# A change to a kernel

A Trainium2 kernel in raw Bass. Each change is traced through the code before it is run; then its result is given, and at the end why.

## The inputs

From the reference program:

~~~python
kernel_name = 'mk_adaln_d2_jaxref_r8_6ab921'
~~~

The reference program's inputs, by name, type and shape:

~~~text
L0_attn_x: float32 [8, 512, 128]
L0_attn_Wp: float32 [128, 32]
L0_attn_bp: float32 [32]
L0_attn_Wo: float32 [32, 128]
L0_attn_bo: float32 [128]
L0_attn_log_neg_lambdas: float32 [2, 16]
L0_attn_B_param: float32 [2, 16]
L0_attn_C_param: float32 [2, 16, 16]
L0_attn_ln_gamma: float32 [128]
L0_attn_ln_beta: float32 [128]
L0_ffn_w1_w: float32 [512, 128]
L0_ffn_w1_s: float32 [512]
L0_ffn_w2_w: float32 [512, 128]
L0_ffn_w2_s: float32 [512]
L0_ffn_h1_w: float32 [512, 512]
L0_ffn_h1_s: float32 [512]
L0_ffn_h2_w: float32 [512, 512]
L0_ffn_h2_s: float32 [512]
L0_ffn_w3_w: float32 [128, 512]
L0_ffn_w3_s: float32 [128]
L0_c: float32 [8, 128]
L0_wmod: float32 [128, 768]
L1_attn_Wq: float32 [128, 1024]
L1_attn_Wk: float32 [128, 1024]
L1_attn_Wv: float32 [128, 256]
L1_attn_Wo: float32 [256, 128]
L1_attn_Wg: float32 [128, 8]
L1_attn_bg: float32 [8]
L1_attn_Wog: float32 [128, 256]
L1_ffn_W1: float32 [128, 512]
L1_ffn_b1: float32 [512]
L1_ffn_A1: float32 [3, 128, 8]
L1_ffn_B1: float32 [3, 8, 512]
L1_ffn_R1: float32 [128, 3]
L1_ffn_W2: float32 [512, 128]
L1_ffn_b2: float32 [128]
L1_ffn_A2: float32 [3, 512, 8]
L1_ffn_B2: float32 [3, 8, 128]
L1_ffn_R2: float32 [512, 3]
L1_c: float32 [8, 128]
L1_wmod: float32 [128, 768]
~~~

## The kernel

This version passes the check below. Parts that the changes do not touch are left out, as marked.

~~~python
from contextlib import ExitStack
import concourse.bass as bass
from concourse import mybir
F32 = mybir.dt.float32
F32R = mybir.dt.float32r
I32 = mybir.dt.int32
I16 = mybir.dt.int16
ACT = mybir.ActivationFunctionType
ALU = mybir.AluOpType
AX_X = mybir.AxisListType.X
P = 128
B = 8
S = 512
T = S // P
D = 128
SD = 32
NH = 8
DV = 32
HV = NH * DV
# ... lines 20 to 23 left out
ER = E * R
AR = ER + E
DK = 128
C = P // 2
NC = S // C
Q = S // 2
LN_EPS = 1e-5
GATE_NORM = 16.0
GLO = 32
W1, W2, H1, H2, W3 = 0, 512, 1024, 3072, 5120
WCOLS = 5632
VO, F1 = 0, 512
VCOLS = 1024
C_IDENT = 0
C_WP = C_IDENT + P
C_SCALE = C_WP + SD
C_GAMMA = C_SCALE + 4 * KH
C_BETA, C_W3S, C_BO, COLS = C_GAMMA + 1, C_GAMMA + 2, C_GAMMA + 3, C_GAMMA + 4
R_B, R_BP, R_LAM, R_C = 0, 1, 2, 3
R_WO = R_C + 2 * SD
ROWS = R_WO + D
L_WO = 0
L_AR1 = L_WO + 2 * D
L_WAR2 = L_AR1 + AR
L_BG = L_WAR2 + KH * (D + AR)
L1COLS = L_BG + 1
SA, CA, GA, SB, CB, GB = range(6)
def build(nc, d, out):
    with ExitStack() as ctx:
# ... lines 53 to 60 stand in the diff
        r["neg_half"] = sb("neg_half", [P, T])
        r["mod"] = sb("mod", [P, 2, 4, B])
        r["gain_ffn0"] = sb("gain_ffn0", [P, B])
        r["l1"] = sb("l1", [P, L1COLS])
        r["wo"] = r["l1"][:, L_WO:L_WO + 2 * D].rearrange("p (q n) -> p q n", q=2)
        r["ar1"] = r["l1"][:, L_AR1:L_AR1 + AR]
        r["war2"] = r["l1"][:, L_WAR2:L_BG].rearrange("p (k n) -> p k n", k=KH)
        r["gate_bias"] = sb("gate_bias", [P, 1])
        r["wg"] = sb("wg", [P, GLO])
        r["cut"], r["start"] = [sb(f"cut{n}", [P, P]) for n in range(2)], sb("start", [P, P])
        r["ahead"], r["cut_saved"] = ctx.enter_context(nc.semaphore("ahead")), ctx.enter_context(nc.semaphore("first_cut_saved"))
        r["ones"] = sb("ones", [P, P])
        with ExitStack() as layer0:
            def sb0(name, shape):
                return layer0.enter_context(nc.sbuf_tensor(name, shape, F32))
            r["gain_attn0"], r["bias_attn0"] = sb0("gain_attn0", [P, B, D]), sb0("bias_attn0", [P, B, D])
            r["ssm_u"] = sb0("ssm_u", [2 * SD, S])
            for name, shape in (("out", [P, T, D]), ("hT", [P, S]), ("state", [P, S]), ("zn", [P, T, D])):
                r[f"ssm_{name}"] = [sb0(f"ssm_{name}{s}", shape) for s in range(2)]
        r["v_hi"] = sb("v_hi", [P, VCOLS], F32R)
        r["v_lo"] = sb("v_lo", [P, VCOLS], F32R)
        r["m_hi"] = sb("m_hi", [P, NH, P], F32R)
        r["m_lo"] = sb("m_lo", [P, NH, P], F32R)
        r["b1s"] = sb("b1s", [3 * GLO, HID], F32R)
        r["b2s"] = sb("b2s", [3 * GLO, D], F32R)
        r["gain_attn1"] = sb("gain_attn1", [P, B, D])
        r["gain_ffn1"] = sb("gain_ffn1", [P, B, D])
        r["h_split"] = [[sb(f"h_{q}{s}", [P, S], F32R) for q in ("hi", "lo")] for s in range(2)]
        r["h_full"] = [sb(f"h_full{s}", [P, S]) for s in range(2)]
        r["norm_out"] = [sb(f"norm_out{s}", [P, S]) for s in range(2)]
        psum = [ctx.enter_context(nc.psum_tensor(f"bank{n}", [P, S], F32)) for n in range(8)]
        with ExitStack() as block0:
            def sb0(name, shape, dt=F32):
                return block0.enter_context(nc.sbuf_tensor(name, shape, dt))
# ... lines 95 to 118 left out
def over(ap, axis, shape):
    return ap.unsqueeze(axis).broadcast_to(shape)
# ... lines 121 to 130 left out
def steps(eng, first, step):
    first()
# ... lines 133 to 141 left out
def norm_buffers(sb, sem, tag, slots):
# ... lines 143 to 149 left out
    } for s in range(slots)]
def norm_moments(dve, r, n, i, tile):
    for t in range(T):
        ins = dve.bn_stats(n["stats"][:, t, :], tile(t))
    ins.then_inc(n["stats_ready"], 1)
    wait_apart(dve, r, n["stats_ready"], i + 1)
    for t in range(T):
        ins = dve.bn_aggr(n["mv"][:, t, :], n["stats"][:, t, :])
    ins.then_inc(n["moments_ready"], 1)
def norm_rstd(pool, r, n, i):
    wait_apart(pool, r, n["moments_ready"], i + 1)
    pool.tensor_scalar(n["var"][:, :], n["mv"][:, :, 1], LN_EPS, None, ALU.add).then_inc(n["var_ready"], 1)
    pool.wait_ge(n["var_ready"], i + 1)
    pool.tensor_tensor(n["rstd"][:, :], n["var"][:, :], r["neg_half"][:, :], ALU.pow).then_inc(n["rstd_ready"], 1)
def norm_apply(dve, n, i, tile):
    dve.wait_ge(n["rstd_ready"], i + 1)
    for t in range(T):
        ins = dve.tensor_scalar(n["out"][:, t, :], tile(t), n["mv"][:, t, 0:1], n["rstd"][:, t:t + 1], ALU.subtract, ALU.mult)
    ins.then_inc(n["ready"], 1)
def flip(pe, bank, src, r):
    for t in range(T):
        ins = pe.transpose(bank[:, t * P:(t + 1) * P], src(t), r["ident"][:, :])
    return ins
def modulate(act, r, dst, bank, layer, kind, b):
# ... lines 174 to 181 stand in the diff
    return mm
def value_mm(pe, ps, r, h, k):
    for t in (2 * k, 2 * k + 1):
        c = slice(t * P, (t + 1) * P)
        o = (t % 2) * HV
        mm = split_mm(pe, ps[:, o:o + HV], [x[:, c] for x in h], (r["v_hi"][:, VO:VO + HV], r["v_lo"][:, VO:VO + HV]), True, True)
    return mm
def cut_gates(act, r, cut, ps):
    ps, bias = by_chunk(ps[:, 0:P]), r["gate_bias"][:, 0:1]
# ... lines 191 to 198 stand in the diff
    CUTS = (0, 1024, 1792, 2560, 3328, 4096, 4864, WCOLS)
    PIECES = len(CUTS) - 1
    PARTS = (0, 1024, 3328, 4864, WCOLS)
    PART = (0, 1, 1, 1, 2, 2, 3)
    SUMS = len(PARTS) - 1
    STRIPS = 2 * SD
    SPREAD = ("gain_attn0", "bias_attn0", "gain_attn1", "gain_ffn1")
    SPREADS = [(0, 0), (1, 0), (0, 1), (1, 1), (2, 0), (2, 1), (3, 0), (3, 1)]
    SOON = [(0, SA), (0, CA), (0, GA)]
    LATER = [(0, SB), (0, CB), (1, SA), (1, CA), (1, SB), (1, CB), (1, GA), (1, GB), (0, GB)]
    TILES = [(s, 0, m) for s in range(SLOTS) for m in range(KH)] + [(s, k, m) for k in (1, 2) for s in range(SLOTS) for m in range(KH)]
    N = len(TILES)
    N0 = SLOTS * KH
    with ExitStack() as ctx:
        def sb(name, shape, dt=F32):
            return ctx.enter_context(nc.sbuf_tensor(name, shape, dt))
        def within(stack):
            return lambda name, shape, dt=F32: stack.enter_context(nc.sbuf_tensor(name, shape, dt))
        sem = ctx.enter_context(Signals(nc))
        slots = range(SLOTS)
        def pair(name, shape, dt=F32, alloc=sb):
            return [alloc(f"{name}{s}", shape, dt) for s in slots]
        gate_mag, gate_sgn, gate_col = sb("gate_mag", [P, 4 * B]), sb("gate_sgn", [P, 4 * B]), sb("gate_col", [P, 4 * B])
# ... lines 222 to 224 left out
        rows = sb("rows", [STRIPS, ROWS])
# ... lines 226 to 235 left out
        ffn_out = [r["h_full"][s][:, :].rearrange("p (t n) -> p t n", t=T) for s in slots]
        hf = pair("ffn_h", [P, S])
        h, gate = r["h_split"], r["norm_out"]
        full = [sb(f"ffn_full{m}", [P, S]) for m in range(4)]
# ... lines 240 to 242 left out
        hid0 = [[sb(f"ffn_g0_{q}{s}", [P, KH, S], F32R) for q in ("hi", "lo")] for s in slots]
        with ExitStack() as early:
            cT, scT, wmod = within(early)("cT", [P, 2, B]), within(early)("scT", [P, 2, B]), within(early)("wmod", [P, 2, 6, D])
        hid1 = [[sb(f"ffn_g1_{q}{s}", [P, KH, S], F32R) for q in ("hi", "lo")] for s in slots]
        hid = [[hid0[s], hid1[s]] for s in slots]
# ... lines 248 to 252 left out
        m_raw = v_raw[:, 0:NH * P]
        b12 = sb("b12", [3 * GLO, HID + D + 1])
        stage = sb("stage", [P, (NH + 2) * P])
# ... lines 256 to 353 left out
        def piece(k):
            return slice(CUTS[k], CUTS[k + 1])
# ... lines 356 to 359 left out
        with nc.Block() as block:
            @block.sync
            def _(sp):
                def load_x(p):
                    src = d["x"][2 * p:2 * p + 2].rearrange("b (t p) n -> p b t n", p=P)
                    sp.dma_start(r["x"][:, 2 * p:2 * p + 2, :, :], src).then_inc(loaded_x[1 + p], 16)
                def load_w(k):
                    at = slice(PARTS[k], PARTS[k + 1])
                    sp.dma_start(w_raw[:, at], d["w_all"][:, at]).then_inc(loaded_w[k], 16)
                sp.dma_start(rows[:, :], d["rows"]).then_inc(loaded_rows, 16)
                sp.dma_start(cT[:, :, :], d["cT"]).then_inc(loaded_cond, 16)
                sp.dma_start(wmod[:, 0, 0:3, :], d["wmod"][:, 0, 0:3, :]).then_inc(loaded_soon, 16)
                sp.dma_start(r["cols"][:, :], d["cols"]).then_inc(loaded_cols, 16)
# ... lines 373 to 376 left out
                sp.dma_start(wmod[:, 0, 3:6, :], d["wmod"][:, 0, 3:6, :]).then_inc(loaded_later, 16)
                sp.dma_start(wmod[:, 1, :, :], d["wmod"][:, 1, :, :]).then_inc(loaded_later, 16)
                load_x(2)
                load_x(3)
                sp.dma_start(r["wg"][:, :], d["wg"]).then_inc(loaded_keep, 16)
                sp.dma_start(r["l1"][:, :], d["l1"]).then_inc(loaded_keep, 16)
                sp.wait_ge(updated, B)
                sp.dma_start(wqT[:, :, :], d["WqT"]).then_inc(loaded_qk, 16)
                sp.dma_start(wkT[:, :, :], d["WkT"]).then_inc(loaded_qk, 16)
                sp.dma_start(v_raw[:, :], d["v_all"]).then_inc(loaded_l1, 16)
                sp.dma_start(b12[:, :], d["B12"]).then_inc(loaded_l1, 16)
                sp.wait_ge(cut_ready, 1)
                save_cut(sp, r, 0, r["cut_saved"])
            @block.vector
            def _(dve):
# ... lines 392 to 416 left out
                def apply(n, b, dst):
                    dve.wait_ge(n["rstd_ready"], b + 1)
                    for t in range(T):
                        ins = dve.tensor_scalar(dst[:, t, :], x_of(b)[:, t, :], n["mv"][:, b, t, 0:1], n["rstd"][:, b, t:t + 1], ALU.subtract, ALU.mult)
# ... lines 421 to 425 left out
                def modulations(k0, k1, ps):
                    src = ps[:, 0:(k1 - k0) * B].rearrange("p (k b) -> p k b", b=B)
                    dst = r["mod"][:, :, :, :].rearrange("p l k b -> p (l k) b")
                    for one in range(2):
                        dve.tensor_scalar(dst[:, k0 + one:k1:2, :], src[:, one:k1 - k0:2, :], float(one), None, ALU.add).then_inc(mod_ready, 1)
                def gates(k0, k1, ps, at):
                    g = ps[:, at * B:(at + k1 - k0) * B]
                    here = slice(k0 * B, k1 * B)
# ... lines 434 to 451 left out
                def scan(p):
# ... lines 453 to 455 left out
                    dve.tensor_tensor_scan(state[p % 2][0:STRIPS, :], lam_col[:, 0:1].broadcast_to([STRIPS, S]), u[:, :], 0.0, ALU.mult, ALU.add).then_inc(scanned, 1)
# ... lines 457 to 468 left out
                def update(b):
                    z = zn[b % 2]
                    dve.wait_ge(znormed, b - 1)
                    dve.tensor_tensor(z[:, :, :], z[:, :, :], over(r["gain_attn0"][:, b, :], 1, [P, T, D]), ALU.mult).then_inc(gained, 1)
# ... lines 473 to 501 left out
                def prepare():
                    for b in slots:
# ... lines 504 to 514 left out
                    dve.tensor_tensor(b_gap[:, :], rows[:, R_BP:R_BP + 1], bank("gap", 0)[0:STRIPS, 0:1], ALU.subtract).then_inc(gap_ready, 1)
                    dve.wait_ge(gap_ready, 1)
                    dve.tensor_tensor(b_bias[:, :], b_gap[:, :], rows[:, R_B:R_B + 1], ALU.mult).then_inc(bias_ready, 1)
                    dve.wait_ge(cleared, 3)
                    for s in slots:
                        at = slice(s * SD, (s + 1) * SD)
# ... lines 521 to 559 left out
                for i in range(PAIRS):
                    e = 2 * i + 2
                    layer0(i)
                    for j in range(N0, N):
# ... lines 564 to 577 left out
                        if i == 3:
# ... lines 579 to 587 left out
                            if j == 16:
                                lo = slice(2 * GLO, 3 * GLO)
# ... lines 590 to 595 left out
            def _(pool):
# ... lines 597 to 603 left out
                def add_bias(b):
# ... lines 605 to 609 left out
                    pool.tensor_tensor(x_of(b), x_of(b), over(r["bias_attn0"][:, b, :], 1, [P, T, D]), ALU.add).then_inc(biased, 1)
                pool.memset(r["neg_half"][:, :], -0.5).then_inc(r["set_up"], 1)
                pool.memset(r["ones"][:, :], 1.0).then_inc(ones_set, 1)
                for s in slots:
# ... lines 614 to 616 left out
                for b in slots:
# ... lines 618 to 642 left out
                for b in slots:
                    rescale_shift(n_att, b)
                for b in slots:
                    pool.wait_ge(att_h_ready, b + 1)
                    pool.tensor_tensor(h[b][1][:, :], r["h_full"][b][:, :], h[b][0][:, :].bitcast(F32), ALU.subtract).then_inc(att_h_low, 1)
                for tile in (*r["cut"], r["start"]):
                    pool.memset(tile[:, :], 0.0).then_inc(blank, 1)
            @block.scalar
            def _(act):
# ... lines 652 to 676 left out
                def bring_u(p):
# ... lines 678 to 680 left out
                    act.activation(u[:, :], bank("u", p)[0:STRIPS, :], ACT.Identity, scale=rows[:, R_B:R_B + 1], bias=b_bias[:, 0:1]).then_inc(u_ready, 1)
                def spread(k):
                    v, half = SPREADS[k]
                    act.wait_ge(mm, full_at("spread", k))
                    dst = r[SPREAD[v]][:, 4 * half:4 * half + 4, :].rearrange("p b n -> p (b n)")
                    act.copy(dst, bank("spread", k)[:, :]).then_inc(spread_ready, 1)
# ... lines 687 to 689 left out
                def sum_piece(k):
                    act.wait_ge(loaded_w[k], 16)
                    at = slice(PARTS[k], PARTS[k + 1])
# ... lines 693 to 726 left out
                def prepare():
                    for b in slots:
                        act.dma_start(r["x"][:, b, :, :], d["x"][b].rearrange("(t p) n -> p t n", p=P)).then_inc(loaded_x[b], 16)
                    act.wait_ge(loaded_rows, 16)
                    act.activation(lam_col[:, :], rows[:, R_LAM:R_LAM + 1], ACT.Sigmoid).then_inc(lam_ready, 1)
# ... lines 732 to 770 left out
                for i in range(PAIRS):
                    e = 2 * i + 2
                    layer0(i)
                    for j in range(N0, N):
# ... lines 775 to 794 left out
                        if i == 3:
# ... lines 796 to 801 left out
                            if j in (11, 12):
# ... lines 803 to 805 left out
                                act.mul(m_raw[:, k * S:(k + 1) * S], bank("qk", k)[:, :], DK ** -0.5).then_inc(m_copied, 1)
# ... lines 807 to 825 left out
                cut_gates(act, r, r["cut"][0], bank("alpha", 0))[0].then_inc(cut_ready, 1)
                bring_y(B - 1)
            @block.tensor
            def _(pe):
# ... lines 830 to 839 left out
                def project(claim, p):
                    ps = claim(pe, "u", p)
                    for s in slots:
# ... lines 843 to 845 left out
                def z(claim, b):
# ... lines 847 to 849 left out
                    for t in range(T):
                        c = slice(t * P, (t + 1) * P)
# ... lines 852 to 854 left out
                def spread(claim, k):
# ... lines 856 to 858 left out
                    for q in range(4):
                        col = spread_col[:, v, 4 * half + q:4 * half + q + 1].broadcast_to([P, P])
                        ins = pe.matmul(ps[:, q * P:(q + 1) * P], col, r["ident"][:, :], start=True, stop=True)
                    ins.then_inc(mm, 1)
                def vectors(claim, at, which):
                    ps = claim(pe, "mod", at)
                    for k, (layer, kind) in enumerate(which):
                        ins = pe.matmul(ps[:, k * B:(k + 1) * B], wmod[:, layer, kind, :], scT[:, layer, :], start=True, stop=True)
# ... lines 867 to 888 left out
                def prepare(claim):
# ... lines 890 to 896 left out
                    pe.matmul(ps[0:STRIPS, 0:D], rows[0:SD, R_C:R_C + STRIPS], rows[0:SD, R_WO:R_WO + D], start=True, stop=True).then_inc(mm, 1)
                    pe.wait_ge(loaded_cols, 16)
                    ps = claim(pe, "gap", 0)
                    for s in slots:
                        ins = pe.matmul(ps[s * SD:(s + 1) * SD, 0:1], r["wp"][:, :], r["cols"][:, C_BO:C_BO + 1], start=True, stop=True)
                    ins.then_inc(mm, 1)
                    for b in slots:
# ... lines 904 to 1027 left out
def attention_lora(nc, r, psum, out_ap):
    SLOTS = 2
# ... lines 1030 to 1033 left out
    GROUPS = 2
    PER = NH // GROUPS
    KEEP = 3
# ... lines 1037 to 1039 left out
    PAIRS = NH // 2
# ... lines 1041 to 1043 left out
    STATE_CHUNKS = (slice(0, 3, 2), slice(1, 4, 2), slice(5, 6), slice(4, 7, 2))
    LINKS = LATE - 1
    with ExitStack() as ctx:
        def sb(name, shape, dt=F32):
            return ctx.enter_context(nc.sbuf_tensor(name, shape, dt))
        sem = ctx.enter_context(Signals(nc))
        slots = range(SLOTS)
        def pair(name, shape, dt=F32):
            return [sb(f"att_{name}{s}", shape, dt) for s in slots]
# ... lines 1053 to 1057 left out
        qT = pair("qT", [P, NH, S])
        v = pair("v", [P, T, HV])
        og = pair("og", [P, 2, S])
        cum = pair("cum", [P, P])
        ends, total = pair("ends", [P, NC, NH]), pair("total", [P, NC, NH])
        wide = pair("wide", [P, 2, S])
        prob = [sb(f"att_prob{m}", [P, PER, Q]) for m in range(KEEP)]
# ... lines 1065 to 1067 left out
        inner, outer = pair("inner", [P, 2, S]), pair("outer", [P, 2, S])
        wo = pair("wo", [P, 2, D])
        eyes = psum[RING]
        stats_ready, moments_ready, var_ready = sem("att_stats_ready"), sem("att_moments_ready"), sem("att_var_ready")
        rstd_ready, neg_ready, shift_ready, normed = sem("att_rstd_ready"), sem("att_neg_ready"), sem("att_shift_ready"), sem("att_normed")
        def flat(ap):
            return ap.rearrange("p a n -> p (a n)")
        def tokens(ap):
            return ap.rearrange("p (t n) -> p t n", t=T)
        out = [tokens(r["norm_out"][0][:, :]), htok[0][:, :, :]]
        hid = [qT[0][:, s * KH:(s + 1) * KH, :] for s in slots]
        zT = [[sb(f"lora_zT{k}{s}", [3 * GLO, S], F32R)[:, :] for s in slots] for k in range(2)]
        stack = [[tokens(flat(home[:, :, :])[:, k * T * 3 * GLO:(k + 1) * T * 3 * GLO]) for home in (wide[0], og[0])] for k in range(2)]
        upd, res = ([tokens(flat(home[:, :, :])[:, s * S:(s + 1) * S]) for s in slots] for home in (v[0], vw[0]))
        SMALL = (1, E, E, 1, 1, E, ER)
        def small(k, s):
            at, views = (2 * k + s) * T * sum(SMALL), []
            for width in SMALL:
                views.append(flat(state[0][:, :, :])[:, at:at + T * width])
                at += T * width
            return [view if width == 1 else tokens(view) for view, width in zip(views, SMALL)]
        top, shifted, expo, den, inv, share, zg = zip(*(zip(*(small(k, s) for s in slots)) for k in range(2)))
        eyes_set = sem("att_eyes_set")
        ring_mm = sem("att_ring_mm")
        h_ready, h_high, h_low = sem("att_h_ready"), sem("att_h_high"), sem("att_h_low")
        q_ready, v_ready, og_ready, htok_ready = sem("att_q_ready"), sem("att_v_ready"), sem("att_og_ready"), sem("att_htok_ready")
        cut_ready, start_ready, cut_saved = sem("att_cut_ready"), sem("att_start_ready"), sem("att_cut_saved")
        cum_ready, cum_saved = sem("att_cum_ready"), sem("att_cum_saved")
        spread_in = [[sem(f"att_spread_in{m}{q}") for q in range(2)] for m in range(KEEP)]
        ends_ready, total_ready, wide_ready = sem("att_ends_ready"), sem("att_total_ready"), sem("att_wide_ready")
        decay_ready, prob_ready, vw_ready = sem("att_decay_ready"), sem("att_prob_ready"), sem("att_vw_ready")
        fresh_ready, state_ready, grown_ready = sem("att_fresh_ready"), sem("att_state_ready"), sem("att_grown_ready")
        inner_ready, outer_ready, summed, gated = sem("att_inner_ready"), sem("att_outer_ready"), sem("att_summed"), sem("att_gated")
        wo_ready, added = sem("att_wo_ready"), sem("att_added")
        def pair_sems(name):
            return [sem(f"lora_{name}{k}") for k in range(2)]
        stack_cleared, stack_set = sem("lora_stack_cleared"), sem("lora_stack_set")
        top_ready, shifted_ready, expo_ready, den_ready = pair_sems("top_ready"), pair_sems("shifted_ready"), pair_sems("expo_ready"), pair_sems("den_ready")
        inv_ready, share_ready, zg_ready, z_high, z_low, zT_ready = pair_sems("inv_ready"), pair_sems("share_ready"), pair_sems("zg_ready"), pair_sems("z_high"), pair_sems("z_low"), pair_sems("zT_ready")
        lora_mm, hid_ready, scaled, res_ready, stored = sem("lora_mm"), sem("lora_hid_ready"), sem("lora_scaled"), sem("lora_res_ready"), pair_sems("stored")
        end_ready = sem("lora_end_ready")
        def step_uses(b):
            n, p = b + 1 < B, b > 0
            uses = [("score", b, 0), ("score", b, 1)] + [("alpha", b + 1, 0)] * n
            uses += [("q", b, k) for k in range(AHEAD, NH)] + [("og", b, 0), ("og", b, 1)]
            uses += [("v", b + 1, 0), ("v", b + 1, 1)] * n
            uses += [("state", b, q) for q in range(4)] + [("score", b, 2), ("score", b, 3), ("inside", b, 0), ("inside", b, 1)]
            uses += [("y", b - 1, 0)] * p
            if n:
                uses += [("q", b + 1, k) for k in range(AHEAD)] + [("inside", b, 2), ("inside", b, 3), ("cross", b, 0)]
                uses += [("total", b + 1, 0), ("flip", b + 2, 0), ("htok", b + 1, 0), ("cross", b, 1)]
            else:
                uses.append(("ranks", 0, 0))
            return uses
        def lora_uses():
            hid_home, early_home = [2, 3], [4, 5]
# ... lines 1124 to 1160 left out
        class Claims:
            def __init__(self):
                self.made = GIVEN
            def __call__(self, pe, *use):
# ... lines 1165 to 1167 left out
                if held:
                    what, b, k = held[-1]
                    signal, count = {
                        "flip": (h_high, b - 1), "alpha": (start_ready, b), "v": (v_ready, 2 * b + k + 1),
                        "q": (q_ready, b * NH + k + 1),
                        "score": (prob_ready, b * PAIRS + k + 1), "og": (og_ready, 2 * b + k + 1),
                        "htok": (htok_ready, b + 1), "total": (total_ready, b + 1),
# ... lines 1175 to 1189 left out
        def by_head(ap):
            return ap.rearrange("p (h n) -> p h n", h=NH)
        def half_of(ap, u):
            return ap.rearrange("p (t u n) -> p t u n", u=2, n=C)[:, :, u, :]
        def half_rows(u):
            return slice(u * C, (u + 1) * C)
        def group(b, k):
            return prob[(b * GROUPS + k // PER) % KEEP]
        with nc.Block() as block:
            @block.vector
            def _(dve):
                def moments(b):
                    s = b % 2
                    if b >= 4:
                        dve.wait_ge(shift_ready, b - 3)
                    for t in range(T):
                        ins = dve.bn_stats(stats[s][:, t, :], x_tile(b, t))
                    ins.then_inc(stats_ready, 1)
                    dve.wait_ge(stats_ready, b - 1)
                    for t in range(T):
                        ins = dve.bn_aggr(mv[s][:, t, :], stats[s][:, t, :])
                    ins.then_inc(moments_ready, 1)
                def cumulate(b):
                    s = b % 2
# ... lines 1214 to 1220 stand in the diff
                    own = over(r["ident"][:, :].rearrange("p (t n) -> p t n", n=GLO)[:, :, 0:NH], 2, [P, T, 2, NH])
# ... lines 1222 to 1228 stand in the diff
                    dve.tensor_tensor_scan(w, w, eyes[:, :], 0.0, ALU.mult, ALU.add).then_inc(decay_ready, 1)
                def weigh(b, j):
                    g, half = j // 2, j % 2
                    if half == 0:
                        dve.wait_ge(decay_ready, b * PAIRS + 2 * (g + 1))
                        dve.wait_ge(vw_ready, b * NH + (g + 1) * PER)
                    dve.wait_ge(ring_mm, full("score", b, j))
                    ps = bank("score", b, j)[:, :].rearrange("p (e n) -> p e n", e=PER)
                    w = group(b, g * PER)[:, :, half * P:(half + 1) * P]
                    dve.tensor_tensor(w, ps, w, ALU.mult).then_inc(prob_ready, 1)
                def states(b):
                    s = b % 2
                    dve.wait_ge(total_ready, b + 1)
                    dve.wait_ge(fresh_ready, 4 * b + 4)
                    for m in range(1, LATE):
                        if m > 1:
                            dve.wait_ge(state_ready, LINKS * b + m - 1)
                        dve.tensor_tensor(by_head(grown[:, :]), by_head(state[s][:, m - 1, :]), over(total[s][:, m, :], 2, [P, NH, DV]), ALU.mult).then_inc(grown_ready, 1)
                        dve.wait_ge(grown_ready, LINKS * b + m)
                        dve.tensor_tensor(state[s][:, m, :], grown[:, :], state[s][:, m, :], ALU.add).then_inc(state_ready, 1)
                        if m == 3 and b:
                            add(b - 1)
                def across(b, q):
# ... lines 1252 to 1258 stand in the diff
                    dve.tensor_tensor(x_of(b), x_of(b), bank("y", b, 0)[:, :], ALU.add).then_inc(added, 1)
                def route(b, k):
                    s = b % 2
                    if b < 2 and k == 0:
                        dve.wait_ge(stack_set, 2 * b + 2)
                    dve.wait_ge(ring_mm, full("e", b, 1) if k else full("down", b, 0))
                    for t0, t1 in SPANS[k]:
                        ins = dve.tensor_reduce(top[k][s][:, t0:t1], gates_of(b, k, t0, t1)[:, :, ER:AR], AX_X, ALU.max)
                    ins.then_inc(top_ready[k], 1)
                    dve.wait_ge(top_ready[k], b + 1)
                    for t0, t1 in SPANS[k]:
                        ins = dve.tensor_tensor(shifted[k][s][:, t0:t1, :], gates_of(b, k, t0, t1)[:, :, ER:AR], over(top[k][s][:, t0:t1], 2, [P, t1 - t0, E]), ALU.subtract)
                    ins.then_inc(shifted_ready[k], 1)
                    dve.wait_ge(expo_ready[k], b + 1)
                    dve.tensor_reduce(den[k][s], expo[k][s], AX_X, ALU.add).then_inc(den_ready[k], 1)
                    dve.wait_ge(den_ready[k], b + 1)
                    dve.reciprocal(inv[k][s], den[k][s]).then_inc(inv_ready[k], 1)
                    dve.wait_ge(inv_ready[k], b + 1)
                    dve.tensor_tensor(share[k][s], expo[k][s], over(inv[k][s], 2, [P, T, E]), ALU.mult).then_inc(share_ready[k], 1)
                    dve.wait_ge(share_ready[k], b + 1)
                    for t0, t1 in SPANS[k]:
                        z = gates_of(b, k, t0, t1)[:, :, 0:ER].rearrange("p t (e n) -> p t e n", e=E)
                        g = zg[k][s][:, t0:t1, :].rearrange("p t (e n) -> p t e n", e=E)
                        ins = dve.tensor_tensor(g, z, over(share[k][s][:, t0:t1, :], 3, [P, t1 - t0, E, R]), ALU.mult)
# ... lines 1283 to 1285 left out
                    dve.tensor_copy(parts[:, :, 0:3:2, 0:ER].bitcast(F32R), over(zg[k][s], 2, [P, T, 2, ER])).then_inc(z_high[k], 1)
                    dve.wait_ge(z_high[k], b + 1)
                    dve.tensor_tensor(parts[:, :, 1, 0:ER], zg[k][s], parts[:, :, 0, 0:ER], ALU.subtract).then_inc(z_low[k], 1)
                def route_end(q):
                    b, k, s = LAST, 1, LAST % 2
                    at, done = slice(2 * q, 2 * q + 2), LAST + 1 + q
# ... lines 1292 to 1295 left out
                    dve.tensor_tensor(shifted[k][s][:, at, :], z[:, :, ER:AR], over(top[k][s][:, at], 2, [P, 2, E]), ALU.subtract).then_inc(shifted_ready[k], 1)
# ... lines 1297 to 1301 left out
                    dve.tensor_tensor(share[k][s][:, at, :], expo[k][s][:, at, :], over(inv[k][s][:, at], 2, [P, 2, E]), ALU.mult).then_inc(share_ready[k], 1)
                    dve.wait_ge(share_ready[k], done)
                    g = zg[k][s][:, at, :]
                    dve.tensor_tensor(g.rearrange("p t (e n) -> p t e n", e=E), z[:, :, 0:ER].rearrange("p t (e n) -> p t e n", e=E), over(share[k][s][:, at, :], 3, [P, 2, E, R]), ALU.mult).then_inc(zg_ready[k], 1)
                    dve.wait_ge(zg_ready[k], done)
                    parts = stack[k][s].rearrange("p t (q n) -> p t q n", q=3)[:, at, :, :]
                    dve.tensor_copy(parts[:, :, 0:3:2, 0:ER].bitcast(F32R), over(g, 2, [P, 2, 2, ER])).then_inc(z_high[k], 1)
                    dve.wait_ge(z_high[k], done)
                    dve.tensor_tensor(parts[:, :, 1, 0:ER], g, parts[:, :, 0, 0:ER], ALU.subtract).then_inc(z_low[k], 1)
                def scale_end(q):
                    s = LAST % 2
                    at = slice(2 * q, 2 * q + 2)
# ... lines 1314 to 1317 left out
                    dve.tensor_tensor(upd[s][:, at, :], y, r["gain_ffn1"][:, LAST:LAST + 1, :].broadcast_to([P, 2, D]), ALU.mult).then_inc(scaled, 1)
# ... lines 1319 to 1323 left out
                def scale(b):
# ... lines 1325 to 1328 left out
                    g = r["gain_ffn1"][:, b:b + 1, :].broadcast_to([P, 2, D])
# ... lines 1330 to 1332 left out
                dve.tensor_tensor(by_chunk(eyes[:, :]), over(r["ident"][:, 0:C], 1, [P, NC, C]), over(r["ident"][:, C:P], 1, [P, NC, C]), ALU.add).then_inc(eyes_set, 1)
# ... lines 1334 to 1375 left out
            def _(pool):
# ... lines 1377 to 1392 left out
                def decay_v(b, k):
# ... lines 1394 to 1397 left out
                    hs = slice(k * DV, (k + 1) * DV)
                    last = by_chunk(group(b, k)[:, k % PER, :])[:, :, C - 1:C]
                    pool.tensor_tensor(vw[s][:, :, hs], v[s][:, :, hs], last.broadcast_to([P, T, DV]), ALU.mult).then_inc(vw_ready, 1)
                def gain(b):
# ... lines 1402 to 1404 left out
                    pool.tensor_tensor(wo[s][:, :, :], r["wo"], over(r["gain_attn1"][:, b, :], 1, [P, 2, D]), ALU.mult).then_inc(wo_ready, 1)
                def join(b):
# ... lines 1407 to 1410 left out
                    pool.tensor_tensor(outer[s][:, :, C:S], outer[s][:, :, C:S], inner[s][:, :, C:S], ALU.add).then_inc(summed, 1)
                    pool.tensor_tensor(outer[s][:, :, 0:C], inner[s][:, :, 0:C], og[s][:, :, 0:C], ALU.mult)
                def gate(b):
                    s = b % 2
                    pool.wait_ge(summed, b + 1)
                    pool.tensor_tensor(outer[s][:, :, C:S], outer[s][:, :, C:S], og[s][:, :, C:S], ALU.mult).then_inc(gated, 1)
# ... lines 1417 to 1434 left out
                for k in range(PER):
                    decay_v(0, k)
                for b in range(B):
                    if SLOTS <= b + 1:
                        low_h(b + 1)
                    for k in range(PER, NH):
                        decay_v(b, k)
                    gain(b)
                    if b:
                        gate(b - 1)
                    if b == LAST:
                        clear_stack(0)
                        clear_stack(1)
                    rescale(b + 2)
                    if b < LAST:
                        for k in range(PER):
                            decay_v(b + 1, k)
                        join(b)
                low_h(B + 1)
                join(LAST)
                rescale(B + 2)
                gate(LAST)
                for b in range(1, B):
                    if b + 1 < B:
                        low_h(B + b + 1)
                    if b + 2 < B:
                        rescale(B + b + 2)
                    finish(b - 1)
                finish(LAST)
            @block.sync
# ... lines 1465 to 1494 stand in the diff
                    save_cum(b)
                    spread_cum(b)
                    if b:
                        spread_cut(b, 1)
                def tokens_out(b, t0, t1):
                    return out_ap[b].rearrange("(t p) n -> p t n", p=P)[:, t0:t1, :]
                for b in range(LAST):
                    sp.wait_ge(res_ready, b + 1)
                    sp.dma_start(tokens_out(b, 0, T), res[b % 2]).then_inc(stored[b % 2], 16)
                sp.wait_ge(res_ready, LAST + 1)
                sp.dma_start(tokens_out(LAST, 0, 2), res[LAST % 2][:, 0:2, :]).then_inc(stored[LAST % 2], 16)
                sp.wait_ge(end_ready, 1)
                sp.dma_start(tokens_out(LAST, 2, T), res[LAST % 2][:, 2:T, :]).then_inc(stored[LAST % 2], 16)
                sp.wait_ge(stored[0], 16 * (B // 2))
                sp.wait_ge(stored[1], 16 * (B // 2 + 1))
            @block.scalar
            def _(act):
                def normalise(b):
                    s = b % 2
                    act.wait_ge(shift_ready, b - 1)
                    if b == B + 1:
                        act.wait_ge(ring_mm, full("state", LAST - 1, 3))
                    elif b > B + 1:
                        act.wait_ge(ring_mm, full("flip", b - 2, 0))
                    elif b > SLOTS:
                        act.wait_ge(ring_mm, full("flip", b - 1, 0))
                    dst = out[s if b >= B else 0]
                    for t in range(T):
                        ins = act.activation(dst[:, t, :], x_tile(b, t), ACT.Identity, scale=rstd[s][:, t:t + 1], bias=shift[s][:, t:t + 1])
                    ins.then_inc(normed, 1)
                def bring_full(b):
                    act.wait_ge(ring_mm, full("flip", b, 0))
                    modulate(act, r, hT[b % 2][:, :], bank("flip", b, 0)[:, :], 1, 2 * (b >= B), b % B).then_inc(h_ready, 1)
                def bring_high(b):
                    modulate(act, r, h[b % 2][0][:, :], bank("flip", b, 0)[:, :], 1, 2 * (b >= B), b % B).then_inc(h_high, 1)
                def bring_h(b):
                    bring_full(b)
                    bring_high(b)
                def exps(b, k):
                    act.wait_ge(shifted_ready[k], b + 1)
                    act.activation(expo[k][b % 2], shifted[k][b % 2], ACT.Exp).then_inc(expo_ready[k], 1)
                def ranks(b, k):
                    act.wait_ge(ring_mm, full("ranks", b, k))
                    act.copy(zT[k][b % 2], bank("ranks", b, k)[0:3 * GLO, :]).then_inc(zT_ready[k], 1)
                def relu(b, m):
                    act.wait_ge(ring_mm, full("hid", b, m))
                    act.activation(hid[b % 2][:, m, :], bank("hid", b, m)[:, :], ACT.Relu).then_inc(hid_ready, 1)
# ... lines 1542 to 1550 stand in the diff
                    first.then_inc(start_ready, 1)
                def values(b):
                    s = b % 2
                    if b >= 2:
                        act.wait_ge(vw_ready, (b - 1) * NH)
                    for k in range(2):
                        if b:
                            act.wait_ge(ring_mm, full("v", b, k))
                        else:
                            act.wait_ge(r["ahead"], k + 1)
                        act.copy(v[s][:, 2 * k:2 * k + 2, :].rearrange("p c n -> p (c n)"), bank("v", b, k)[:, :]).then_inc(v_ready, 1)
                def query(b, k):
                    act.wait_ge(ring_mm, full("q", b, k))
                    act.copy(qT[b % 2][:, k, :], bank("q", b, k)[:, :]).then_inc(q_ready, 1)
                def out_gates(b):
                    s = b % 2
                    if b >= 2:
                        act.wait_ge(gated, b - 1)
                    for q in range(2):
                        act.wait_ge(ring_mm, full("og", b, q))
                        act.activation(og[s][:, q, :], bank("og", b, q)[:, :], ACT.Sigmoid).then_inc(og_ready, 1)
                def keep_total(b):
                    s = b % 2
# ... lines 1574 to 1576 left out
                    act.copy(total[s][:, :, :].rearrange("p c n -> p (c n)"), bank("total", b, 0)[:, 0:NC * NH]).then_inc(total_ready, 1)
# ... lines 1578 to 1586 left out
                def keep_inner(b, g):
                    if b >= 2:
                        act.wait_ge(gated, b - 1)
                    for u in range(2):
                        act.wait_ge(ring_mm, full("inside", b, 2 * g + u))
                        src = bank("inside", b, 2 * g + u)[:, 0:Q].rearrange("p (t n) -> p t n", n=C)
# ... lines 1593 to 1599 left out
                for b in range(LAST):
                    gates(b + 1)
                    for k in range(AHEAD, NH):
# ... lines 1603 to 1614 left out
                for k in range(AHEAD, NH):
# ... lines 1616 to 1652 left out
                for q in range(2):
                    half = slice(2 * q * P, (2 * q + 2) * P)
                    act.wait_ge(ring_mm, full("ranks", LAST, 2 * q + 1))
                    act.copy(zT[1][LAST % 2][:, half], bank("ranks", LAST, 2 * q + 1)[0:3 * GLO, half]).then_inc(zT_ready[1], 1)
            @block.tensor
            def _(pe):
# ... lines 1659 to 1679 left out
                def out_gates(b):
                    for q in range(2):
                        ps = claim(pe, "og", b, q)
                        at = slice(VO + HV + q * P, VO + HV + (q + 1) * P)
# ... lines 1684 to 1687 left out
                def totals(b):
                    pe.wait_ge(ends_ready, b + 1)
                    ps = claim(pe, "total", b, 0)
                    pe.matmul(ps[:, 0:NC * NH], r["ones"][:, :], ends[b % 2][:, :, :].rearrange("p c n -> p (c n)"), start=True, stop=True).then_inc(ring_mm, 1)
                def score(b, j):
                    s, g, half = b % 2, j // 2, j % 2
                    heads = slice(g * PER, (g + 1) * PER)
                    pe.wait_ge(q_ready, b * NH + heads.stop)
                    ps = claim(pe, "score", b, j)[:, :].rearrange("p (e t n) -> p e t n", e=PER, n=C)
                    for t in range(2):
                        for u in range(2):
                            at = (2 * half + t) * P + u * C
                            mm = pe.matmul(ps[half_rows(u), :, t, :], hT[s][:, at:at + C], qT[s][:, heads, at:at + C], start=True, stop=True)
                    mm.then_inc(ring_mm, 1)
                def inside(b, g):
# ... lines 1703 to 1706 left out
                    for t in range(T):
                        for u in range(2):
                            for e in range(PER):
                                k = g * PER + e
                                mm = pe.matmul(ps[u][e * DV:(e + 1) * DV, t * C:(t + 1) * C], v[s][half_rows(u), t, k * DV:(k + 1) * DV], group(b, k)[half_rows(u), e, t * C:(t + 1) * C], start=True, stop=True)
                            if t == T - 1:
                                mm.then_inc(ring_mm, 1)
                def states(b):
                    s = b % 2
                    pe.wait_ge(htok_ready, b + 1)
                    pe.wait_ge(vw_ready, (b + 1) * NH)
                    ps = [claim(pe, "state", b, q) for q in range(4)]
                    for m in range(LATE):
                        t, u = m // 2, m % 2
                        at = STATE_SLOT[m] * HV
                        mm = pe.matmul(ps[STATE_BANK[m]][:, at:at + HV], htok[s][half_rows(u), t, :], vw[s][half_rows(u), t, :], start=True, stop=True)
                        if m in (2, 3, 5, 6):
                            mm.then_inc(ring_mm, 1)
                def cross(b, q):
                    s = b % 2
                    pe.wait_ge(q_ready, b * NH + (q + 1) * PER)
                    pe.wait_ge(fresh_ready, 4 * b + 1)
                    ps = claim(pe, "cross", b, q)
                    for m in range(1, NC):
                        if m > 1:
                            pe.wait_ge(state_ready, LINKS * b + m - 1)
                        cc = slice(m * C, (m + 1) * C)
                        for e in range(PER):
                            k = q * PER + e
                            mm = pe.matmul(ps[e * DV:(e + 1) * DV, cc], state[s][:, m - 1, k * DV:(k + 1) * DV], qT[s][:, k, cc], start=True, stop=True)
                    mm.then_inc(ring_mm, 1)
                def output(b):
# ... lines 1739 to 1742 left out
                    for t in range(T):
                        c = slice(t * P, (t + 1) * P)
# ... lines 1745 to 1755 left out
                def flip_ranks(b, k):
                    pe.wait_ge(z_low[k], b + 1)
                    ps = claim(pe, "ranks", b, k)
                    for t in range(T):
                        mm = pe.transpose(ps[0:3 * GLO, t * P:(t + 1) * P], stack[k][b % 2][:, t, :], r["ident"][:, :])
                    mm.then_inc(ring_mm, 1)
                def layer1(b, m):
                    if m == 0:
                        pe.wait_ge(h_low, B + b - 1)
                    at = slice(F1 + m * P, F1 + (m + 1) * P)
# ... lines 1766 to 1789 left out
                for b in range(B):
# ... lines 1791 to 1795 left out
                    for k in range(AHEAD, NH):
# ... lines 1797 to 1843 left out
                for q in range(2):
                    pe.wait_ge(z_low[1], LAST + 1 + q)
                    ps = claim(pe, "ranks", LAST, 2 * q + 1)
                    for t in (2 * q, 2 * q + 1):
                        mm = pe.transpose(ps[0:3 * GLO, t * P:(t + 1) * P], stack[1][LAST % 2][:, t, :], r["ident"][:, :])
# ... lines 1849 to 1854 left out
def kernel(**inputs):
# ... lines 1856 to 1864 left out
    wg = np.zeros((D, GLO), np.float32)
    wg[:, :NH] = a["L1_attn_Wg"]
    b12 = np.zeros((3 * GLO, HID + D + 1), np.float32)
    b12[:, HID + D] = 1
    for q in range(3):
        rows = slice(q * GLO, q * GLO + ER)
        b12[rows, :HID], b12[rows, HID:HID + D] = a["L1_ffn_B1"].reshape(ER, HID), a["L1_ffn_B2"].reshape(ER, D)
        b12[rows, HID + D] = 1.0 / R
        if q != 1:
            b12[q * GLO + ER, :HID], b12[q * GLO + ER, HID:HID + D] = a["L1_ffn_b1"], a["L1_ffn_b2"]
# ... lines 1875 to 1877 left out
    for h in range(2):
        at = slice(h * SD // 2, (h + 1) * SD // 2)
# ... lines 1880 to 1884 left out
    for t in range(T):
        bg[t * GLO:t * GLO + NH] = col(a["L1_attn_bg"])
    WAR2 = np.concatenate([a["L1_ffn_W2"], A2, a["L1_ffn_R2"]], 1)
    arrays = {
# ... lines 1889 to 1895 left out
        "rows": np.tile(np.concatenate([
# ... lines 1897 to 1901 left out
        "WqT": a["L1_attn_Wq"].reshape(D, NH, DK).transpose(2, 1, 0),
        "WkT": a["L1_attn_Wk"].reshape(D, NH, DK).transpose(2, 1, 0),
# ... lines 1904 to 1909 left out
    for name, x in arrays.items():
        x = np.ascontiguousarray(x)
        given[f"in_{name}"] = x
        d[name] = nc.dram_tensor(f"in_{name}", x.shape, _mybir.dt.from_np(x.dtype), kind="ExternalInput").ap()
    out = nc.dram_tensor("out", (B, S, D), _mybir.dt.float32, kind="ExternalOutput").ap()
# ... lines 1915 to 1917 left out
~~~

## The check

Each version is built for the chip and then run in the instruction-level simulator with its race detector on. The run must end, and the outputs must be finite and agree with the reference within bounds. A version can fail by a data race, a semaphore race, a deadlock, NaN or inf, wrong values, a read of memory that it has not written, or a refusal by the build. The simulator fills memory that was never written with NaN and refuses most reads of bytes that still belong to an earlier tile.

## Change 1, to the kernel above

~~~diff
--- before.py
+++ after.py
@@ -53,8 +53,8 @@
         def sb(name, shape, dt=F32):
             return ctx.enter_context(nc.sbuf_tensor(name, shape, dt))
         r = {"set_up": ctx.enter_context(nc.semaphore("set_up"))}
-        r["cut_rows"] = nc.dram_tensor("cut_rows", (B, NH, 2, Q), F32, kind="Internal").ap()
-        r["cum_rows"] = nc.dram_tensor("cum_rows", (B, NH, S), F32, kind="Internal").ap()
+        r["cut_rows"] = nc.dram_tensor("cut_rows", (B, 2, GLO, Q), F32, kind="Internal").ap()
+        r["cum_rows"] = nc.dram_tensor("cum_rows", (B, GLO, S), F32, kind="Internal").ap()
         r["x"] = sb("x", [P, B, T, D])
         r["cols"] = sb("cols", [P, COLS])
         r["ident"] = r["cols"][:, C_IDENT:C_IDENT + P]
@@ -174,8 +174,6 @@
     return act.activation(dst, bank, ACT.Identity, scale=r["mod"][:, layer, kind + 1, bass.ds(b, 1)], bias=r["mod"][:, layer, kind, bass.ds(b, 1)])
 def by_chunk(ap):
     return ap.rearrange("p (c n) -> p c n", n=C)
-def gate_rows(t):
-    return slice(t * GLO, t * GLO + NH)
 def gate_mm(pe, ps, r, hT):
     for t in range(T):
         mm = pe.matmul(ps[t * GLO:(t + 1) * GLO, 0:P], r["wg"][:, :], hT[:, t * P:(t + 1) * P], start=True, stop=True)
@@ -191,8 +189,9 @@
     return (act.activation(by_chunk(cut[:, :])[:, :, 1:C], ps[:, :, 1:C], ACT.Sigmoid, scale=1.0 / GATE_NORM, bias=bias),
             act.activation(by_chunk(r["start"][:, :])[:, :, 0:1], ps[:, :, 0:1], ACT.Sigmoid, scale=1.0 / GATE_NORM, bias=bias))
 def save_cut(sp, r, b, saved):
-    for t in range(T):
-        sp.dma_start(r["cut_rows"][b, :, :, t * C:(t + 1) * C], by_chunk(r["cut"][b % 2][gate_rows(t), :])).then_inc(saved, 16)
+    for u in range(2):
+        rows = r["cut_rows"][b, u].rearrange("g (t n) -> t g n", n=C)
+        sp.dma_start(rows, r["cut"][b % 2][:, u * C:(u + 1) * C]).then_inc(saved, 16)
 def front(nc, d, r, psum):
     SLOTS = 2
     PAIRS = B // SLOTS
@@ -1214,7 +1213,7 @@
                     if b:
                         dve.wait_ge(start_ready, b)
                     if b >= 2:
-                        dve.wait_ge(cum_saved, 16 * T * (b - 1))
+                        dve.wait_ge(cum_saved, 16 * (b - 1))
                     dve.tensor_tensor_scan(cum[s][:, :], r["cut"][s][:, :], r["start"][:, :], 0.0, ALU.mult, ALU.add).then_inc(cum_ready, 1)
                     dve.wait_ge(cum_ready, b + 1)
                     last = over(by_chunk(cum[s][:, :])[:, :, C - 1:C], 1, [P, T, 2, NH])
@@ -1222,7 +1221,7 @@
                     dve.tensor_tensor(ends[s][:, :, :].rearrange("p (t u) n -> p t u n", u=2), last, own, ALU.mult).then_inc(ends_ready, 1)
                 def scan(b, j):
                     n, q = b * GROUPS + j // 2, j % 2
-                    dve.wait_ge(spread_in[n % KEEP][q], 32 * (n // KEEP + 1))
+                    dve.wait_ge(spread_in[n % KEEP][q], 16 * (n // KEEP + 1))
                     if n == 0:
                         dve.wait_ge(eyes_set, 1)
                     w = prob[n % KEEP][:, 2 * q:2 * q + 2, :].rearrange("p e n -> p (e n)")
@@ -1252,7 +1251,7 @@
                     s = b % 2
                     dve.wait_ge(ring_mm, full("cross", b, q))
                     if q == 0:
-                        dve.wait_ge(wide_ready, 16 * NH * (b + 1))
+                        dve.wait_ge(wide_ready, 32 * (b + 1))
                     dve.tensor_tensor(outer[s][:, q, C:S], bank("cross", b, q)[:, C:S], wide[s][:, q, C:S], ALU.mult).then_inc(outer_ready, 1)
                 def add(b):
                     dve.wait_ge(ring_mm, full("y", b, 0))
@@ -1465,30 +1464,31 @@
             def _(sp):
                 def save_cum(b):
                     sp.wait_ge(cum_ready, b + 1)
-                    for t in range(T):
-                        sp.dma_start(r["cum_rows"][b, :, t * P:(t + 1) * P], cum[b % 2][gate_rows(t), :]).then_inc(cum_saved, 16)
-                    sp.wait_ge(cum_saved, 16 * T * (b + 1))
+                    sp.dma_start(r["cum_rows"][b].rearrange("g (t n) -> t g n", n=P), cum[b % 2][:, :]).then_inc(cum_saved, 16)
+                    sp.wait_ge(cum_saved, 16 * (b + 1))
                 def spread_cut(b, g):
                     n = b * GROUPS + g
                     if n >= KEEP:
                         sp.wait_ge(ring_mm, full("inside", (n - KEEP) // GROUPS, 2 * ((n - KEEP) % GROUPS) + 1))
                     for q in range(2):
-                        for u in range(2):
-                            heads = r["cut_rows"][b, g * PER + 2 * q:g * PER + 2 * q + 2, u, :]
-                            sp.dma_start(prob[n % KEEP][half_rows(u), 2 * q:2 * q + 2, :], over(heads, 0, [C, 2, Q])).then_inc(spread_in[n % KEEP][q], 16)
+                        first = g * PER + 2 * q
+                        heads = r["cut_rows"][b, :, first:first + 2, :].rearrange("u h n -> u (h n)")
+                        dst = prob[n % KEEP][:, 2 * q:2 * q + 2, :].rearrange("p h n -> p (h n)")
+                        sp.dma_start(dst, over(heads, 1, [2, C, S])).then_inc(spread_in[n % KEEP][q], 16)
                 def spread_cum(b):
                     if b >= 2:
                         sp.wait_ge(outer_ready, 2 * (b - 1))
-                    for k in range(NH):
-                        rows = slice(k % PER * DV, (k % PER + 1) * DV)
-                        sp.dma_start(wide[b % 2][rows, k // PER, C:S], r["cum_rows"][b, k:k + 1, C:S].broadcast_to([DV, S - C])).then_inc(wide_ready, 16)
+                    for q in range(2):
+                        heads = r["cum_rows"][b, q * PER:(q + 1) * PER, C:S]
+                        dst = wide[b % 2][:, q, C:S]
+                        sp.dma_start(dst, over(heads, 1, [PER, DV, S - C])).then_inc(wide_ready, 16)
                 for b in range(B):
                     if b:
                         sp.wait_ge(cut_ready, b)
                         save_cut(sp, r, b, cut_saved)
-                        sp.wait_ge(cut_saved, 16 * T * b)
+                        sp.wait_ge(cut_saved, 32 * b)
                     else:
-                        sp.wait_ge(r["cut_saved"], 16 * T)
+                        sp.wait_ge(r["cut_saved"], 32)
                     spread_cut(b, 0)
                     if b == 0:
                         spread_cut(b, 1)
@@ -1542,9 +1542,9 @@
                 def gates(b):
                     act.wait_ge(ring_mm, full("alpha", b, 0))
                     if b > 2:
-                        act.wait_ge(cut_saved, 16 * T * (b - 2))
+                        act.wait_ge(cut_saved, 32 * (b - 2))
                     elif b == 2:
-                        act.wait_ge(r["cut_saved"], 16 * T)
+                        act.wait_ge(r["cut_saved"], 32)
                     act.wait_ge(cum_ready, b)
                     made, first = cut_gates(act, r, r["cut"][b % 2], bank("alpha", b, 0))
                     made.then_inc(cut_ready, 1)
~~~

### Trace

1. The hunks, in order.
 - DRAM `cut_rows` goes from (B, NH, 2, Q) to (B, 2, GLO, Q), and `cum_rows` from (B, NH, S) to (B, GLO, S).
 - The helper `gate_rows` is removed.
 - `save_cut` issues two DMAs, one per `u`, instead of four, one per `t`.
 - `cumulate` waits on `cum_saved` at 16 per batch. `scan` waits on `spread_in` at 16 per use. `across` waits on `wide_ready` at 32 per batch.
 - `save_cum` is one DMA of the whole `cum` tile.
 - `spread_cut` is one DMA per `q` over 128 partitions. `spread_cum` is two DMAs of 128 partitions.
 - The waits on `cut_saved` and `r["cut_saved"]` become multiples of 32, in the SP loop and in ACT `gates`.

2. Shapes of `save_cut`. Here GLO = 32, C = 64, Q = 256, T = 4. `r["cut_rows"][b, u]` is [32, 256], and `"g (t n) -> t g n"` with n = 64 gives [4, 32, 64]. The source `cut[:, u*C:(u+1)*C]` is [128, 64]. Both hold 8192 elements. Flattened, source partition p = t*32 + g meets destination (t, g). `gate_mm` writes `ps[t * GLO:(t + 1) * GLO, 0:P]`, so head g of tile t is partition t*32 + g. For t = 3, g = 7, u = 1: partition 103, columns 64..127, go to `cut_rows[b, 1, 7, 192:256]`. The old code put the same elements at `[b, 7, 1, 192:256]`. The values agree.

3. Can a DMA take two sides of different rank? The same question arises in all the new DMAs. The Trainium skill on DMA describes each side's access pattern as looked at separately for its slowest dimension, and reports copies run with the two sides' dims split differently. Its forbidden form is an SBUF side whose later dim steps partitions. Every SBUF side here is [128, n], with partitions in dim 0 only, and the extra dims are on the DRAM side. The printed lines show no shape test by the builder; this stays a residual risk, not a finding.

4. Are the additional rows of `cut` written? The old DMA read only rows t*32..t*32+7; the new one reads all 128. The Pool memset `pool.memset(tile[:, :], 0.0)` covers each whole tile of `r["cut"]`, chunk column 0 included. `cut_gates` writes `by_chunk(cut[:, :])[:, :, 1:C]` on all partitions from `ps[:, 0:P]`, which four matmuls fill on 4 * 32 rows. `wg` has 32 columns, zero beyond NH. So rows 8..31 of each strip hold sigmoids of finite numbers, and those DRAM rows are never read back. The memset against the SP read is ordered through `cut_ready` as much as the old read of column 0 was; the ACT wait on `blank` is in lines left out, and the diff does not move it.

5. `save_cum`. `cum_rows[b]` is [32, 512], rearranged to [4, 32, 128]; the source is [128, 128]. `tensor_tensor_scan(cum[s][:, :], ...)` writes all 128 partitions, and `start` is blanked wholly too. Partition t*32 + g, column n, lands at `[g, t*128 + n]`, which is the old place with g as head. All of it is written.

6. `spread_cut`. For g = 1, q = 1 and PER = 4, `first` = 4 + 2 = 6. `cut_rows[b, :, 6:8, :]` is [2, 2, 256]. The h stride is 256 and n is contiguous 256, so `(h n)` merges into one 512 run. `over(heads, 1, [2, C, S])` is [2, 64, 512], against a destination [128, 512] whose two heads of 256 are adjacent. Partition u*64 + c receives half u, as `half_rows(u)` did before. A repeated source is allowed; only a repeated destination element is a hazard, and none is repeated.

7. `spread_cum`. For q = 1, heads 4..7 and columns 64..511 make [4, 448], widened to [4, 32, 448]. The destination `wide[b % 2][:, 1, C:S]` is [128, 448]. Partition e*32 + d receives head 4 + e. The old rows were `k % PER * DV` with slot `k // PER`, the same placement. No partition is missed.

8. Counts for the cut. Two DMAs per save give 32. At b = 0 the front signals `r["cut_saved"]` up to 32, which `wait_ge(r["cut_saved"], 32)` meets. At b = 1 `cut_saved` reaches 32 = 32*1; at b = 7 it reaches 224 = 32*7. ACT `gates(3)` reuses cut slot 1 and waits for 32*(3-2) = 32, the save of b = 1. `gates(7)` waits for 160, the saves 1..5. Could a later save fill an earlier count? SP waits for the total of save b before it goes on to save b + 1, so no. Both DMAs of one save must finish for 32.

9. Counts for the cumulative rows. One DMA per batch: SP waits 16*(b+1), that is 16 to 128. DVE at b = 2 waits for 16, the save of b = 0, before overwriting slot 0; at b = 7 it waits for 96, the saves 0..5, of which 5 shares its slot. Correct.

10. Counts for `spread_in`. n runs 0..15 with KEEP = 3, one DMA per (n, q), 16 per use. n = 0 waits for 16, n = 3 for 32, n = 15 for 16*6 = 96. Reuse of a prob slot is gated by `wait_ge(ring_mm, full("inside", ...))`, which follows the earlier scan, so two uses of one semaphore do not overlap.

11. Counts for `wide_ready`: two DMAs, 32 per batch, 32*(b+1) from 32 to 256. Could batch b + 1 increments meet the wait for batch b? `spread_cum(b + 1)` waits for `outer_ready` at 2*b, the reads of b - 1, so this order also depends on where `cumulate(b + 1)` stands on DVE against `across(b, 0)`; that loop is left out. The gates of both ends are unmoved, and the change only replaces eight increments by two with no wait removed, so the printed lines show no new overlap. Nothing here can be followed to a failure.

12. DMA mechanics. The slowest dims 2 and 128 give k = 2, and 4 and 128 give k = 4. The skill says the remaining 16 - k increments are posted at once, so only the full count proves landing; every wait above asks for full counts. Descriptors per engine stay in the hundreds at most, far below 65,535. Each DRAM region belongs to one b, and each read-back follows a full wait on SP (`cut_saved`, `cum_saved`), so no queue order is relied upon.

13. Leftovers. `gate_rows` has no remaining printed use, nor does a `16 * T` count on these semaphores. SBUF use does not grow.

14. Weighing. Values, counts and initialised rows all close. The riskiest access is the full 128-partition read of `cut` and its split-rank DMA; the blanking memset, the whole-tile `cut_gates` and the equal flat order close it. What remains is a builder test on DMA shapes or a wait in an unprinted line. The forecast is a pass.

Verdict before the run: it passes the check (chance of passing: 82 in 100).

### Result

The version failed with a semaphore race.

~~~text
SemaphoreRace: DVE (I-4244) waits for semaphore $132 att_wide_ready >= 32, which can be met by SP (I-5501) (incremented it to 16), SP (I-5502) (incremented it to 32) and also by SP (I-5512) (incremented it to 48), SP (I-5513) (incremented it to 64): on hardware the wait may pass after either.
~~~

## Trying a fix

DVE's first `across(0, 0)` waits for `wide_ready` at 32, the sum of the two DMAs of `spread_cum(0)` (to 16, to 32). The pair of `spread_cum(1)` (to 48, to 64) adds to the same semaphore, and for b = 1 no `outer_ready` wait precedes it. Step 11 raised this overlap and dropped it. Formerly both sides had 32 rows outermost, so k was 16. `over(heads, 1, [PER, DV, S - C])` puts 4 outermost on the source, so k is 4 and the sequencer posts the other 12 increments at once, likely what lost the order behind batch 0. A repair can separate adjacent batches. One semaphore per `wide` slot does: batch b + 2 waits for `outer_ready` at 2*(b + 1), behind batch b's wait. `cut_saved`, `cum_saved` and `spread_in` are already gated.

~~~diff
--- before.py
+++ after.py
@@ -1094,5 +1094,5 @@
         cum_ready, cum_saved = sem("att_cum_ready"), sem("att_cum_saved")
         spread_in = [[sem(f"att_spread_in{m}{q}") for q in range(2)] for m in range(KEEP)]
-        ends_ready, total_ready, wide_ready = sem("att_ends_ready"), sem("att_total_ready"), sem("att_wide_ready")
+        ends_ready, total_ready, wide_ready = sem("att_ends_ready"), sem("att_total_ready"), [sem(f"att_wide_ready{s}") for s in slots]
         decay_ready, prob_ready, vw_ready = sem("att_decay_ready"), sem("att_prob_ready"), sem("att_vw_ready")
         fresh_ready, state_ready, grown_ready = sem("att_fresh_ready"), sem("att_state_ready"), sem("att_grown_ready")
@@ -1252,5 +1252,5 @@
                     dve.wait_ge(ring_mm, full("cross", b, q))
                     if q == 0:
-                        dve.wait_ge(wide_ready, 32 * (b + 1))
+                        dve.wait_ge(wide_ready[s], 32 * (b // 2 + 1))
                     dve.tensor_tensor(outer[s][:, q, C:S], bank("cross", b, q)[:, C:S], wide[s][:, q, C:S], ALU.mult).then_inc(outer_ready, 1)
                 def add(b):
@@ -1482,5 +1482,5 @@
                         heads = r["cum_rows"][b, q * PER:(q + 1) * PER, C:S]
                         dst = wide[b % 2][:, q, C:S]
-                        sp.dma_start(dst, over(heads, 1, [PER, DV, S - C])).then_inc(wide_ready, 16)
+                        sp.dma_start(dst, over(heads, 1, [PER, DV, S - C])).then_inc(wide_ready[b % 2], 16)
                 for b in range(B):
                     if b:
~~~

Each slot semaphore receives 32 per use, and the waits run 32, 64, 96, 128 for its four batches. The next increments on it are issued only after `outer_ready` shows the earlier batch read, hence after its wait. All uses of `wide_ready` must be printed, since the change altered its counts. The cost is one more semaphore, with likely room for it. A second race that this one hid, in the spread DMAs, is the main remaining risk and looks small. Chance of passing: 88 in 100.

The patched version passed the check.

The passing run confirms that one semaphore per `wide` slot removes the reported race; the patched version was not run on a chip. The patch cures the fault and gives up nothing of the change: the regrouped DMAs and their overlap stay. "likely what lost the order" is a guess that no run tested. "All uses of `wide_ready` must be printed" guessed at left-out lines, and the run shows no other use failing.

## Why change 1 failed

An increment that a wait did not count is safe when it is ordered after the wait, or after the increments that the wait counted. The message shows that the race detector found neither order for batch 1's pair. The Trainium skill on DMA agrees: one semaphore per in-flight slot. The kernel before also let both batches signal one semaphore, with no `outer_ready` wait before batch 1's DMAs; why it passed is not settled.

Harm on a chip is unclear, not run. `save_cum(1)`, also k = 4 by its shapes, likely uses the same four engines; its strongly ordered increments, awaited through `cum_saved`, would follow batch 0's data.

The trace in hindsight. Step 11 asked the right question, "Could batch b + 1 increments meet the wait for batch b?", and closed it with "the change only replaces eight increments by two with no wait removed". That takes the passing code's silence as proof.

It also says `spread_cum(b + 1)` waits for `outer_ready` at 2*b; at b = 0 the line `if b >= 2` skips that wait. Even for later b, the gate covers only the reads of b - 1, not the DVE wait of b. For batch 1, `save_cum(1)` waits on `cum_ready` 2 and `cum_saved` 32, neither signalled by `across(0, 0)`. A DVE order that puts `cumulate(1)` after `across(0, 0)` could have supplied the missing order; that loop is left out, so the printed code left the question open, and the message answers it.

Step 12 rests on "every wait above asks for full counts". That does not settle `wide_ready`, where a full count may mix two batches. It computed k = 4 and the early increments without applying them to this shared semaphore. Step 14's "Values, counts and initialised rows all close" is therefore false for the counts on `wide_ready`; the patched version gives each slot its own count.

To carry over. When DMAs that signal a double-buffered tile are regrouped, check for each wait whether the next batch's DMAs on the same semaphore can be issued before it passes, with increments not ordered after those it counts, starting with the first batches that the reuse gate skips; an unchanged gate is no proof.
